# A change to a kernel

A Trainium2 kernel in raw Bass. Each change is traced through the code before it is run; then its result is given, and at the end why.

## The inputs

From the reference program:

~~~python
kernel_name = 'mk_decoder_postln_d1_seqx_r8_3276b5'
~~~

The reference program's inputs, by name, type and shape:

~~~text
x: float32 [8, 128, 128]
ctx_1024: float32 [8, 77, 128]
L0_attn_w_qkv: float32 [128, 384]
L0_attn_b_qkv: float32 [384]
L0_attn_w_out: float32 [128, 128]
L0_attn_b_out: float32 [128]
L0_xattn_Wq: float32 [128, 128]
L0_xattn_bq: float32 [128]
L0_xattn_Wk: float32 [128, 128]
L0_xattn_bk: float32 [128]
L0_xattn_Wv: float32 [128, 128]
L0_xattn_bv: float32 [128]
L0_xattn_Wo: float32 [128, 128]
L0_xattn_bo: float32 [128]
L0_ffn_gate_w: float32 [128, 8]
L0_ffn_w1: float32 [8, 128, 512]
L0_ffn_b1: float32 [8, 512]
L0_ffn_w2: float32 [8, 512, 128]
L0_ffn_b2: float32 [8, 128]
~~~

## The kernel

This version passes the check below. Parts that the changes do not touch are left out, as marked.

~~~python
from contextlib import ExitStack
import concourse.bass as bass
from concourse import mybir
F32 = mybir.dt.float32
I32 = mybir.dt.int32
U32 = mybir.dt.uint32
BF16 = mybir.dt.bfloat16
ACT = mybir.ActivationFunctionType
ALU = mybir.AluOpType
AX = mybir.AxisListType
P = 128
B, S, D = 8, 128, 128
H, HD = 16, 8
G, J = 4, 4
Q = 32
NQ = S // Q
W = 16
SK = 77
BAND = 32
E, FF = 8, 512
FC = FF // P
EPS = 1e-5
MASKED = -1e30
NB = B * S // P + E - 1
GATE, TOKEN = D, D + 1
RW = D + 2
NO_TOKEN = B * S
CAPACITY = B * S
SLOTS = E * CAPACITY + (E - 1) * P
PACK = 8
class Chain:
    pass
def build(nc, t, out, slots):
    with ExitStack() as ctx:
        def sb(name, shape, dt=F32):
            return ctx.enter_context(nc.sbuf_tensor(name, shape, dt))
        def sem(name):
            return ctx.enter_context(nc.semaphore(name))
        ps = ctx.enter_context(nc.psum_tensor("ps", [P, 8, 512], F32))
        bank = lambda i: ps[:, i, :]
        BACK, FEAT, AV, OUT = 4, 5, 6, 7
        PLACE, SPARE = 0, 2
        UNITS = 2 * B
# ... lines 44 to 63 left out
        before = sb("before", [P, P], BF16)
# ... lines 65 to 70 left out
        neg_half = sb("neg_half", [P, 4])
# ... lines 72 to 110 left out
        qx = sb("qx", [P, B, NQ, J, Q])
# ... lines 112 to 124 left out
        stats = sb("stats", [S, B, 6])
        mv = sb("mv", [S, B, 2])
        var_eps = sb("var_eps", [S, B])
        rstd = sb("rstd", [S, B])
        def attention(name, n_keys, scale, masked, at):
            c = Chain()
            c.n_keys, c.scale, c.masked, c.at = n_keys, scale, masked, at
# ... lines 132 to 189 left out
        self_.key_blocks = (1, 2, 0, 3)
        cross.sums = tuple((i, 3, NQ, 0) for i in range(3))
        cross.key_blocks = (0, 1, 2)
        self_.loads_v, cross.loads_v = ((0, 32), (1, 32), (2, 32), (3, 32)), ((0, 32), (1, 32), (2, SK - 64))
        s_x = [sem(f"s_x{half}") for half in range(2)]
        s_context = sem("s_context")
        s_context_t_ps = sem("s_context_t_ps")
        s_context_t = sem("s_context_t")
        shifted = sb("shifted", [P, B, E])
        exps = sb("exps", [P, B, E])
        ranked = sb("ranked", [P, B, E])
        top = sb("top", [P, B])
        top_rank = sb("top_rank", [P, B])
        sum_exps = sb("sum_exps", [P, B])
        rank = sb("rank", [P, E])
        rank_i = sb("rank_i", [P, E], I32)
        chosen = sb("chosen", [P, 2 * B, E], BF16)
        place = sb("place", [P, B, E])
        slot_f = sb("slot_f", [P, B])
        slot_of = sb("slot_of", [P, B], U32)
        reaches = sb("reaches", [1, E, B])
        n_blocks = sb("n_blocks", [1, E])
        gaps = sb("gaps", [1, E])
        below = sb("below", [1, E, E])
        end_block = sb("end_block", [1, E])
        ended = sb("ended", [1, 16, E])
        skipped = sb("skipped", [1, 16, E])
        n_skipped = sb("n_skipped", [1, 16])
        first_row = sb("first_row", [1, 16], I32)
        n_ended = sb("n_ended", [1, 16])
        digits = sb("digits", [1, 2, PACK])
        packs_f = sb("packs_f", [1, 2])
        packs = sb("packs", [1, 2], I32)
        vx_flat = vx[:].rearrange("p b c j w g -> p (b c j w g)")
        w1_all = vx_flat[:, 0:E * FF].rearrange("p (e f) -> p e f", e=E)
        w2_all = sb("w2_all", [P, E, FC, D])
        qx_flat = qx[:].rearrange("p b a j y -> p (b a j y)")
        xin = qx_flat[:, 0:NB * RW].rearrange("p (j r) -> p j r", j=NB)
        normed = qx_flat[:, NB * RW:NB * (RW + D)].rearrange("p (j r) -> p j r", j=NB)
        xin_t = av_all[:].rearrange("p b u s -> p (b u s)")[:, 0:NB * P].rearrange("p (j r) -> p j r", j=NB)
        hid = pt[:].rearrange("p n k -> p (n k)")[:, 0:2 * FC * P].rearrange("p (a c n) -> p a c n", a=2, c=FC)
        pad = sb("pad", [P, PACK, RW])
        gated = sb("gated", [P, 2, D])
        s_chosen = sem("s_chosen")
        s_rank_i = sem("s_rank_i")
        s_rank = sem("s_rank")
        s_logits_ps = sem("s_logits_ps")
        BATCHES = ((0, 4), (4, 6), (6, 8))
        s_top = sem("s_top")
        s_shifted = sem("s_shifted")
        s_ranked = sem("s_ranked")
        s_top_rank = sem("s_top_rank")
        s_exps = sem("s_exps")
        s_sums = sem("s_sums")
        s_token = sem("s_token")
        s_place_ps = sem("s_place_ps")
        s_placed = sem("s_placed")
        s_mine = sem("s_mine")
        s_slot_f = sem("s_slot_f")
        s_routed = sem("s_routed")
        s_reaches = sem("s_reaches")
        s_n_blocks = sem("s_n_blocks")
        s_gaps = sem("s_gaps")
        s_below = sem("s_below")
        s_end_block = sem("s_end_block")
        s_ended = sem("s_ended")
        s_skipped = sem("s_skipped")
        s_n_skipped = sem("s_n_skipped")
        s_first_row = sem("s_first_row")
        s_n_ended = sem("s_n_ended")
        s_digits = sem("s_digits")
        s_packs_f = sem("s_packs_f")
        s_packs = sem("s_packs")
        s_w1_all = sem("s_w1_all")
        s_w2_all = sem("s_w2_all")
        s_sorted = [sem(f"s_sorted{i}") for i in range(len(BATCHES))]
        s_xin_t_ps = sem("s_xin_t_ps")
        s_cur = sem("s_cur")
        s_up_ps = sem("s_up_ps")
        s_hid = sem("s_hid")
        s_down_ps = sem("s_down_ps")
        s_plus_b2 = sem("s_plus_b2")
        s_gated = sem("s_gated")
        s_fin_stats = sem("s_fin_stats")
        s_fin_mv = sem("s_fin_mv")
        s_fin_var = sem("s_fin_var")
        s_fin_rstd = sem("s_fin_rstd")
        s_fin = sem("s_fin")
        s_out = sem("s_out")
        s_xin = [sem(f"s_xin{j}") for j in range(NB)]
        s_xin_t = sem("s_xin_t")
        ROWS = B // 2
        CH = 2
        NCH = B // CH
        def spread_head(c, queue, half, j, s):
            for i, n in c.loads_v:
                queue.dma_start(vx[Q * j:Q * j + n, halves(half), i, j, :, :],
                                v_sb[Q * i:Q * i + n, halves(half), j, :, :]).then_inc(s, 16)
        halves = lambda half: slice(ROWS * half, ROWS * half + ROWS)
        pair = lambda n: 2 * (n % 2)
        of_pair = lambda k: slice(CH * k, CH * k + CH)
        PAIRS = 2 * NCH
        def expert(packed, j):
            return (packed[j // PACK] // E ** (j % PACK)) % E
        block = ctx.enter_context(nc.Block())
        @block.sync
        def _(sp):
            for half in range(2):
                sp.dma_start(x0[:, halves(half), :], t["x"][halves(half)].rearrange("b s d -> s b d")).then_inc(s_x[half], 16)
            b_qkv = t["L0_attn_b_qkv"]
            col = lambda v: v.rearrange("(p a) -> p a", a=1)
            row = lambda v: v.rearrange("(a d) -> a d", a=1).broadcast_to([P, D])
            for i, v in ((0, b_qkv[0:D]), (1, b_qkv[D:2 * D]), (4, b_qkv[2 * D:])):
                sp.dma_start(bias_cols[:, i:i + 1], col(v)).then_inc(s_small, 16)
            sp.dma_start(bias_rows[:, 0, :], row(t["L0_attn_b_out"])).then_inc(s_small, 16)
            sp.dma_start(w_out[:], t["L0_attn_w_out"]).then_inc(s_small, 16)
            sp.dma_start(context[:], t["ctx_1024"].rearrange("b s d -> s b d")).then_inc(s_context, 16)
            for i, n in enumerate(("Wq", "Wk", "Wv", "Wo")):
                sp.dma_start(w_cross[:, i, :], t["L0_xattn_" + n]).then_inc(s_w_cross, 16)
            for i, v in ((2, t["L0_xattn_bq"]), (3, t["L0_xattn_bk"]), (5, t["L0_xattn_bv"])):
                sp.dma_start(bias_cols[:, i:i + 1], col(v)).then_inc(s_w_late, 16)
            sp.dma_start(bias_rows[:, 1, :], row(t["L0_xattn_bo"])).then_inc(s_w_late, 16)
            sp.dma_start(b1_rows[:], t["L0_ffn_b1"].rearrange("e (c p) -> (e c) p", p=P)).then_inc(s_w_late, 16)
            sp.dma_start(gate_w[:], t["L0_ffn_gate_w"]).then_inc(s_w_late, 16)
            def spread_values(c, half, heads):
                sp.wait_ge(c.s_v_sb, half + 1)
                if not c.masked:
                    sp.wait_ge(s_av_ps, (half + 1) * B)
                for j in heads:
                    spread_head(c, sp, half, j, c.s_vx[half])
            sp.wait_ge(s_vx_zero, 2)
            spread_values(self_, 0, range(J - 1))
            spread_values(self_, 1, range(J))
            sp.dma_start(b2_all[:].rearrange("p e d -> p (e d)"),
                         t["L0_ffn_b2"].rearrange("(a e) d -> a (e d)", a=1).broadcast_to([P, E * D])).then_inc(s_b2_all, 16)
            def load_w2(first, after):
                sp.wait_ge(s_av_ps, after)
                sp.dma_start(w2_all[:, first:first + 2], t["L0_ffn_w2"][first:first + 2].rearrange("e (c p) d -> p e c d", p=P)).then_inc(s_w2_all, 16)
            load_w2(0, 4)
            load_w2(2, 6)
            spread_values(cross, 0, range(J))
            load_w2(4, 11)
            load_w2(6, 13)
            spread_values(cross, 1, range(J))
            sp.wait_ge(s_pad, 2)
            parts = slots.rearrange("(p n) r -> p (n r)", p=P)
            pads = pad[:].rearrange("p a r -> p (a r)")
            for first in range(0, SLOTS // P, PACK):
                end = min(first + PACK, SLOTS // P)
                sp.wait_ge(s_av_ps, UNITS + 2 + first // PACK)
                sp.dma_start(parts[:, first * RW:end * RW], pads[:, 0:(end - first) * RW]).then_inc(s_prefilled, 16)
            sp.wait_ge(s_av_ps, 2 * UNITS)
            sp.dma_start(w1_all, t["L0_ffn_w1"].rearrange("e d f -> d e f")).then_inc(s_w1_all, 16)
            sp.wait_ge(s_first_row, 1)
            row_of_block = lambda j: sp.value_load(first_row[0:1, j:j + 1], min_val=0, max_val=SLOTS - P)
            ahead = [row_of_block(j) for j in range(3)]
            for s_batch, (first, end) in zip(s_sorted, BATCHES):
                sp.wait_ge(s_batch, 16 * (end - first))
            for j in range(NB):
                row = ahead[j] if j < len(ahead) else row_of_block(j)
                sp.dma_start(xin[:, j, :], slots[bass.ds(row, P), :]).then_inc(s_xin[j], 16)
        @block.gpsimd
        def _(pool):
            g = nc.gpsimd
            g.memset(ones[:], 1.0).then_inc(s_ones, 1)
            g.iota(row_i[:], pattern=[[1, Q]], base=0, channel_multiplier=0).then_inc(s_iota, 1)
            pool.wait_ge(s_ones, 1)
            g.affine_select(out=ident[:], in_=ones[:], compare_op=ALU.is_equal, fill=0.0, base=0,
                            pattern=[[-1, P]], channel_multiplier=1).then_inc(s_ident, 1)
            for a, (at, _, n) in enumerate(self_.windows):
                last = g.iota(rel_i[:, at:at + n], pattern=[[1, n]], base=-Q if a else 0, channel_multiplier=0)
            last.then_inc(s_iota, 1)
            pool.wait_ge(s_iota, 2)
            g.tensor_copy(row_f[:], row_i[:]).then_inc(s_const, 1)
            g.tensor_copy(rel[:], rel_i[:]).then_inc(s_const, 1)
            g.memset(vx_flat[:, 0:4096], 0.0).then_inc(s_vx_zero, 1)
            g.memset(ones_bf[:], 1.0).then_inc(s_sort_half, 1)
            g.memset(wide[:], 1.0).then_inc(s_wide, 1)
            g.memset(neg_half[:], -0.5).then_inc(s_neg_half, 1)
            g.iota(rank_i[:], pattern=[[-1, E]], base=E, channel_multiplier=0).then_inc(s_rank_i, 1)
            g.iota(x2_rows[:, :, TOKEN:RW].bitcast(I32), pattern=[[S, B], [0, 1]], base=0, channel_multiplier=1).then_inc(s_token, 1)
            g.memset(pad[:, :, 0:TOKEN], 0.0).then_inc(s_pad, 1)
            g.iota(pad[:, :, TOKEN:RW].bitcast(I32), pattern=[[0, PACK], [0, 1]], base=NO_TOKEN, channel_multiplier=0).then_inc(s_pad, 1)
            g.memset(prob_x[:], 0.0).then_inc(s_pads, 1)
            g.iota(sizes_i[:], pattern=[[P, B]], base=0, channel_multiplier=0).then_inc(s_sort_half, 1)
# ... lines 375 to 380 left out
            last.then_inc(s_bases, 1)
            pool.wait_ge(s_rank_i, 1)
            g.tensor_copy(rank[:], rank_i[:]).then_inc(s_rank, 1)
            pool.wait_ge(s_same_row, 1)
            g.tensor_copy(twice_bf[:].rearrange("p (h y) -> p h y", h=2), same_row[:].unsqueeze(1).broadcast_to([P, 2, Q])).then_inc(s_twice_bf, 1)
            pool.wait_ge(s_sort_half, 4)
            g.affine_select(out=before[:], in_=ones_bf[:], compare_op=ALU.is_ge, fill=0.0, base=-1,
                            pattern=[[1, P]], channel_multiplier=-1).then_inc(s_sort, 1)
            g.tensor_copy(sizes[:], sizes_i[:]).then_inc(s_sort, 1)
            g.tensor_copy(blocks[:], blocks_i[:]).then_inc(s_sort, 1)
            g.affine_select(out=up_to[:], in_=up_to[:], compare_op=ALU.is_ge, fill=0.0, base=0,
                            pattern=[[1, E], [-1, E]], channel_multiplier=0).then_inc(s_sort, 1)
            pool.wait_ge(s_bases, 3)
            g.tensor_copy(bases[:], bases_i[:]).then_inc(s_sort, 1)
            g.tensor_copy(starts[:], starts_i[:]).then_inc(s_sort, 1)
            def residual():
                pool.wait_ge(self_.s_out_bias, 1)
                g.tensor_tensor(x_bo[:], x0[:], out_bias[:, 0, :].unsqueeze(1).broadcast_to([S, B, D]), ALU.add).then_inc(self_.s_x_bo, 1)
            def residual_pair(k):
                pool.wait_ge(cross.s_out_bias, 1)
                pool.wait_ge(s_normed, k + 1)
                g.tensor_tensor(x_bo[:, of_pair(k), :], x1[:, of_pair(k), :], out_bias[:, 1, :].unsqueeze(1).broadcast_to([S, CH, D]),
                                ALU.add).then_inc(cross.s_x_bo, 1)
            def power(n):
                pool.wait_ge(s_var_eps, n + 1)
                r = of_pair(n % NCH)
                g.tensor_tensor(rstd[:, r], var_eps[:, r], neg_half[:, 0:CH], ALU.pow).then_inc(s_rstd, 1)
            def queries(half):
                pool.wait_ge(self_.s_qn, half + 1)
                g.tensor_scalar(qx[:, halves(half), :, J - 1, :].rearrange("p b a y -> p (b a) y"),
                                qn[:, halves(half), :].rearrange("p b (a y) -> p (b a) y", y=Q),
                                head_mask[:, J - 1:J], 1.0, ALU.mult, ALU.mult).then_inc(self_.s_qx_pool, 1)
            def queries_pair(k):
                pool.wait_ge(cross.s_qn, k + 1)
                for j in range(J):
                    last = g.tensor_scalar(qx[:, of_pair(k), :, j, :].rearrange("p b a y -> p (b a) y"),
                                           qn[:, of_pair(k), :].rearrange("p b (a y) -> p (b a) y", y=Q),
                                           head_mask[:, j:j + 1], 1.0, ALU.mult, ALU.mult)
                last.then_inc(cross.s_qx_pool, 1)
            pool.wait_ge(s_head_mask, 1)
            queries(0)
            pool.wait_ge(s_vx_zero, 2)
            pool.wait_ge(self_.s_v_sb, 1)
            spread_head(self_, g, 0, J - 1, s_vx_last)
            queries(1)
            pool.wait_ge(s_pt, 2)
            residual()
            def sort_tiles(i):
                first, end = BATCHES[i]
                if i == 0:
                    pool.wait_ge(s_prefilled, 16 * -(-(SLOTS // P) // PACK))
                    pool.wait_ge(s_token, 1)
                pool.wait_ge(s_normed, NCH + end // CH)
                pool.wait_ge(s_routed, 2 * i + 2)
                for b in range(first, end):
                    g.indirect_dma_start(slots[:, :], bass.IndirectOffsetOnAxis(ap=slot_of[:, b:b + 1], axis=0), x2_rows[:, b, :], None).then_inc(s_sorted[i], 16)
            for n in range(PAIRS):
                power(n)
                if n >= 1 and n <= NCH:
                    queries_pair(n - 1)
                if n < NCH:
                    residual_pair(n)
                if n == PAIRS - 2:
                    sort_tiles(0)
            sort_tiles(1)
            sort_tiles(2)
            out_rows = out.rearrange("b s d -> (b s) d")
            def rows_out(j):
                pool.wait_ge(s_fin, j + 1)
                g.indirect_dma_start(out_rows, bass.IndirectOffsetOnAxis(ap=xin[:, j, TOKEN:RW].bitcast(U32), axis=0), normed[:, j, :], None,
                                     bounds_check=B * S - 1, oob_is_err=False).then_inc(s_out, 16)
            for j in range(NB):
                pool.wait_ge(s_fin_var, j + 1)
                g.tensor_tensor(rstd[:, j % 2:j % 2 + 1], var_eps[:, j % 2:j % 2 + 1], neg_half[:, 0:1], ALU.pow).then_inc(s_fin_rstd, 1)
                if j >= 1:
                    rows_out(j - 1)
            rows_out(NB - 1)
            pool.wait_ge(s_out, 16 * NB)
        @block.tensor
        def _(pe):
            mm, tr = nc.tensor.matmul, nc.tensor.transpose
            def project(w, x_t, half, n, to_bank, s):
                mm(bank(to_bank)[:, 0:ROWS * n], w, x_t[:, halves(half), 0:n], start=True, stop=True).then_inc(s, 1)
            def project_values(c, half, to_bank):
                by_rows = c.w[2].rearrange("p (g j d) -> p j d g", g=G, j=J)
                for i in range(ROWS):
                    last = mm(bank(to_bank)[0:c.n_keys, i * D:(i + 1) * D], c.kv_t[:, ROWS * half + i, 0:c.n_keys], by_rows,
                              start=True, stop=True)
                last.then_inc(c.s_v_ps, 1)
            def value_bias(c):
                mm(bank(OUT)[:, c.at * D:c.at * D + D], bias_cols[:, 4 + c.at:5 + c.at].broadcast_to([P, P]), c.w[3],
                   start=True, stop=True).then_inc(s_bias_ps, 1)
            def scores(m):
                c, n = chains[m // UNITS], m % UNITS
                b, half = divmod(n, 2)
                if m >= 2:
                    pe.wait_ge(s_prob, m - 1)
                if c.masked and n in (0, 2 * ROWS):
                    pe.wait_ge(c.s_qx_dve, b // ROWS + 1)
                    pe.wait_ge(c.s_qx_pool, b // ROWS + 1)
                    pe.wait_ge(c.s_kn, b // ROWS + 1)
                if not c.masked and n % (2 * CH) == 0:
                    pe.wait_ge(c.s_qx_pool, b // CH + 1)
                    if n == 0:
                        pe.wait_ge(c.s_kn, 2)
                rows = [slice(Q * (2 * half + i), Q * (2 * half + i) + Q) for i in range(2)]
                to = [bank(pair(m) + i) for i in range(2)]
                if c.masked:
                    for i in range(2):
                        for h in range(2):
                            mm(to[i][64 * h:64 * h + 64, 0:320], twice_bf[rows[i], :], band[rows[i], :], start=True, stop=False,
                               tile_position=(rows[i].start, 64 * h), skip_group_check=True)
                for a, (at, key, size) in enumerate(c.windows):
                    for i in range(2):
                        for h in range(2):
                            last = mm(to[i][64 * h:64 * h + 64, at:at + size], qx[rows[i], b, a, 2 * h:2 * h + 2, :].rearrange("p j y -> p (j y)"),
                                      c.kn[rows[i], b, key:key + size], start=not c.masked, stop=not c.masked or a == NQ - 1,
                                      tile_position=(rows[i].start, 64 * h), skip_group_check=True)
                last.then_inc(s_scores, 1)
            def values(m):
# ... lines 501 to 503 left out
                if n == 0:
                    pe.wait_ge(c.s_vx[0], 16 * (J - 1 if c.masked else J) * len(c.loads_v))
                if m == 0:
                    pe.wait_ge(s_vx_last, 16 * len(c.loads_v))
                if n == 2 * ROWS:
                    pe.wait_ge(c.s_vx[1], 16 * J * len(c.loads_v))
                if u == 0 and m >= 2:
                    pe.wait_ge(s_av, m // 2)
                size = 10 if c.masked else 3 * NQ
                blocks_of = pt[:, n % 4, 0:2 * size * Q].rearrange("p (g k y) -> p g k y", g=2, y=Q)
                for k, (i, (first, step, number, query)) in enumerate(zip(c.key_blocks, c.sums)):
                    for h in range(2):
                        o = bank(AV)[64 * h:64 * h + 64, u * S + query:u * S + query + number * Q]
                        last = mm(o, vx[:, b, i, :, :, 2 * u + h].rearrange("p j w -> p (j w)"), blocks_of[:, h, first:first + step * (number - 1) + 1:step, :],
                                  start=k == 0, stop=k == len(c.sums) - 1, tile_position=(0, 64 * h), skip_group_check=True)
                last.then_inc(s_av_ps, 1)
            def filler(b, n):
                for _ in range(n):
                    mm(bank(b), ones_bf[:], wide[:], start=True, stop=True)
            def back(n):
                if n == 0:
                    pe.wait_ge(cross.s_kn, 2)
                for i in range(CH):
                    pe.wait_ge(s_av, CH * n + i + 1)
                    for u in range(2):
                        at = i * 2 * S + u * S
                        last = tr(bank(BACK)[:, at:at + S], av_all[:, CH * (n % NCH) + i, u, :], ident[:])
                last.then_inc(s_back, 1)
            def features(n):
                pe.wait_ge(s_att, n + 1)
                for i in range(CH):
                    last = tr(bank(BACK)[:, i * S:(i + 1) * S], att[:, CH * (n % NCH) + i, :], ident[:])
                last.then_inc(s_att_t_ps, 1)
            def project_out(n):
                c, k = chains[n // NCH], n % NCH
                pe.wait_ge(c.s_x_bo, 1 if c.masked else k + 1)
                if n == 0:
                    pe.wait_ge(cross.s_v_sb, 1)
                mm(bank(OUT)[:, 0:CH * D], ident[:], x_bo[:, of_pair(k), :].rearrange("p b d -> p (b d)"), start=True, stop=False)
                pe.wait_ge(s_att_t, n + 1)
                for i in range(CH):
                    last = mm(bank(OUT)[:, i * D:(i + 1) * D], att_t[:, CH * k + i, :], c.w[3], start=False, stop=i == CH - 1)
                last.then_inc(s_out_ps, 1)
            def normed_features(n):
                c, k = chains[n // NCH], n % NCH
                pe.wait_ge(s_normed, n + 1)
                if n == 0:
                    pe.wait_ge(cross.s_v_sb, 2)
                elif n <= NCH:
                    pe.wait_ge(cross.s_qn, n)
                for i in range(CH):
                    last = tr(bank(FEAT)[:, i * S:(i + 1) * S], c.to[:, CH * k + i, :], ident[:])
                last.then_inc(s_feat_ps, 1)
            def next_queries(k):
                pe.wait_ge(s_feat, k + 1)
                mm(bank(FEAT)[:, CH * S:2 * CH * S], cross.w[0], xt[:, of_pair(k), :], start=True, stop=True).then_inc(cross.s_q_ps, 1)
            def gate(k):
                pe.wait_ge(s_feat, NCH + k + 1)
                for b in range(CH * k, CH * k + CH):
                    last = mm(bank(FEAT)[:, 2 * S + b * E:2 * S + (b + 1) * E], x2_t[:, b, :], gate_w[:], start=True, stop=True)
                last.then_inc(s_logits_ps, 1)
            def context_features():
                for half in range(2):
                    for i in range(ROWS):
                        last = tr(bank(BACK + half)[:, i * 96:i * 96 + SK], context[:, ROWS * half + i, :], ident[0:SK, 0:SK])
                    if half == 0:
                        last = tr(bank(BACK)[:, ROWS * 96:ROWS * 96 + E * FC], b1_rows[:], ident[0:E * FC, 0:E * FC])
                    last.then_inc(s_context_t_ps, 1)
            def keep_clock(b, n):
                for _ in range(n):
                    mm(bank(b)[:, 0:P], ones[:], ones[:], start=True, stop=True)
# ... lines 575 to 612 left out
            LAST_STEPS = (3, 1, 5, 4, 1, 0)
# ... lines 614 to 661 left out
            def features_of_block(j):
                pe.wait_ge(s_xin[j], 16)
                if j >= 2:
                    pe.wait_ge(s_xin_t, j - 1)
                tr(bank(6 + j % 2)[:, 0:P], xin[:, j, 0:D], ident[:]).then_inc(s_xin_t_ps, 1)
            def up(j, slot):
                pe.wait_ge(s_cur, j + 1)
                pe.wait_ge(s_xin_t, j + 1)
                for c in range(FC):
                    last = mm(bank(2 * slot + c // 2)[:, c % 2 * P:(c % 2 + 1) * P], w1_cur[:, slot, c * P:(c + 1) * P],
                              xin_t[:, j, :], start=True, stop=True)
                    if c % 2:
                        last.then_inc(s_up_ps, 1)
            def down(j, slot, first=False):
                e = expert(packed, j)
                if not first:
                    pe.wait_ge(s_gated, j - 1)
                for c in range(FC):
                    if c % 2 == 0:
                        pe.wait_ge(s_hid, 2 * j + c // 2 + 1)
                    last = mm(bank(4 + slot)[:, 0:D], hid[:, slot, c, :], w2_all[:, bass.ds(e, 1), c, :].rearrange("p a n -> p (a n)"),
                              start=c == 0, stop=c == FC - 1)
                last.then_inc(s_down_ps, 1)
# ... lines 685 to 700 left out
        def _(act):
            copy = lambda o, i: nc.scalar.activation(o, i, ACT.Copy)
            act.dma_start(w_qkv[:], t["L0_attn_w_qkv"]).then_inc(s_w_qkv, 16)
            def queries(half, from_bank):
                act.wait_ge(self_.s_q_ps, half + 1)
                if half == 0:
                    act.wait_ge(self_.s_q_bias, 1)
                nc.scalar.activation(qn[:, halves(half), :].rearrange("p b s -> p (b s)"), bank(from_bank), ACT.Identity,
                                     bias=self_.q_bias[:], scale=self_.scale).then_inc(self_.s_qn, 1)
            def next_queries(k):
                act.wait_ge(cross.s_q_ps, k + 1)
                if k == 0:
                    act.wait_ge(cross.s_q_bias, 1)
                nc.scalar.activation(qn[:, of_pair(k), :].rearrange("p b s -> p (b s)"), bank(FEAT)[:, CH * S:2 * CH * S], ACT.Identity,
                                     bias=cross.q_bias[:], scale=cross.scale).then_inc(cross.s_qn, 1)
            def values(c, half, from_bank):
                act.wait_ge(c.s_v_ps, half + 1)
                if half == 0 and c.masked:
                    act.wait_ge(s_v_ones, 1)
                if not c.masked:
                    act.wait_ge(self_.s_vx[half], 16 * (J - 1 + half) * len(self_.loads_v))
                    if half == 0:
                        act.wait_ge(s_vx_last, 16 * len(self_.loads_v))
                n = c.n_keys
                copy(v_sb[0:n, halves(half), :, 0:HD, :].rearrange("p b j d g -> p (b j) (d g)"),
                     bank(from_bank)[0:n, :].rearrange("p (n m) -> p n m", m=HD * G)).then_inc(c.s_v_sb, 1)
            def exponentials(m):
                c, n = chains[m // UNITS], m % UNITS
                act.wait_ge(s_mx, m + 1)
                if m >= 2:
                    act.wait_ge(s_pt, m - 1)
                for i in range(2):
                    for a, (at, _, size) in enumerate(c.windows):
                        o = c.prob[:, n % 2, i, at:at + size] if c.masked else c.prob[:, n % 2, i, a, 0:size]
                        last = nc.scalar.activation(o, bank(pair(m) + i)[:, at:at + size], ACT.Exp, bias=mx[:, m % 2, i, a:a + 1])
                last.then_inc(s_prob, 1)
            def read_values(b):
                act.wait_ge(s_av_ps, 2 * b + 2)
                copy(av_all[:, b % B].rearrange("p u s -> p (u s)"), bank(AV)[:, 0:2 * S]).then_inc(s_av, 1)
            def att_features(n):
                act.wait_ge(s_att_t_ps, n + 1)
                copy(att_t[:, of_pair(n % NCH), :].rearrange("p b s -> p (b s)"), bank(BACK)[:, 0:CH * S]).then_inc(s_att_t, 1)
            def normed_features(n):
                act.wait_ge(s_feat_ps, n + 1)
                to = xt if n < NCH else x2_t
                copy(to[:, of_pair(n % NCH), :].rearrange("p b s -> p (b s)"), bank(FEAT)[:, 0:CH * S]).then_inc(s_feat, 1)
            def exps_of_shifts(i):
                tiles = slice(*BATCHES[i])
                act.wait_ge(s_shifted, i + 1)
                nc.scalar.activation(exps[:, tiles, :], shifted[:, tiles, :], ACT.Exp).then_inc(s_exps, 1)
            def context_columns(half):
                act.wait_ge(s_context_t_ps, half + 1)
                copy(context_t[:, halves(half), 0:SK],
                     bank(BACK + half)[:, 0:ROWS * 96].rearrange("p (b s) -> p b s", s=96)[:, :, 0:SK]).then_inc(s_context_t, 1)
                if half == 0:
                    copy(b1_t[:], bank(BACK)[:, ROWS * 96:ROWS * 96 + E * FC]).then_inc(s_b1_sb, 1)
# ... lines 757 to 791 left out
            def block_features(j):
                act.wait_ge(s_xin_t_ps, j + 1)
                copy(xin_t[:, j, :], bank(6 + j % 2)[:, 0:P]).then_inc(s_xin_t, 1)
            def hidden(j, slot):
                for c in range(FC):
                    if c % 2 == 0:
                        act.wait_ge(s_up_ps, 2 * j + 1 + c // 2)
                    last = nc.scalar.activation(hid[:, slot, c, :], bank(2 * slot + c // 2)[:, c % 2 * P:(c % 2 + 1) * P], ACT.Gelu, bias=b1_cur[:, slot, c:c + 1])
                    if c % 2:
                        last.then_inc(s_hid, 1)
# ... lines 802 to 808 left out
        def _(dve):
            v = nc.vector
            def query_bias(c):
                v.tensor_scalar(c.q_bias[:], bias_cols[:, 2 * c.at:2 * c.at + 1], c.scale, None, ALU.mult).then_inc(c.s_q_bias, 1)
            def keys(c, half, from_bank):
                dve.wait_ge(c.s_k_ps, half + 1)
                n = c.n_keys
                v.tensor_scalar(c.kn[:, halves(half), 0:n], bank(from_bank)[:, 0:ROWS * n].rearrange("p (b s) -> p b s", b=ROWS),
                                bias_cols[:, 2 * c.at + 1:2 * c.at + 2], None, ALU.add).then_inc(c.s_kn, 1)
            def queries(half):
                dve.wait_ge(self_.s_qn, half + 1)
                for j in range(J - 1):
                    last = v.tensor_scalar(qx[:, halves(half), :, j, :].rearrange("p b a y -> p (b a) y"),
                                           qn[:, halves(half), :].rearrange("p b (a y) -> p (b a) y", y=Q),
                                           head_mask[:, j:j + 1], None, ALU.mult)
                last.then_inc(self_.s_qx_dve, 1)
            def output_bias(c):
                dve.wait_ge(s_bias_ps, 2)
                v.tensor_tensor(out_bias[:, c.at, :], bank(OUT)[:, c.at * D:c.at * D + D], bias_rows[:, c.at, :], ALU.add).then_inc(c.s_out_bias, 1)
            def maxima(m):
                c = chains[m // UNITS]
                dve.wait_ge(s_scores, m + 1)
                both = ps[:, pair(m):pair(m) + 2, :]
                to = mx[:, m % 2]
                if c.masked:
                    v.tensor_reduce(to[:, :, 1:3], both[:, :, 64:256].rearrange("p g (a k) -> p g a k", a=2), AX.X, ALU.max, negate=True)
                    v.tensor_reduce(to[:, :, 0:4:3], both.rearrange("p g (a k) -> p g a k", a=2)[:, :, :, 0:64], AX.X, ALU.max, negate=True).then_inc(s_mx, 1)
                else:
                    v.tensor_reduce(to, both[:, :, 0:NQ * SK].rearrange("p g (a k) -> p g a k", a=NQ), AX.X, ALU.max, negate=True).then_inc(s_mx, 1)
            def keys_first(m):
                c, n = chains[m // UNITS], m % UNITS
                dve.wait_ge(s_prob, m + 1)
                if m >= 4:
                    dve.wait_ge(s_av_ps, m - 3)
                size = 2 * 320 if c.masked else 2 * NQ * 96
                of = c.prob[:, n % 2].rearrange("p g k -> p (g k)") if c.masked else c.prob[:, n % 2].rearrange("p g a k -> p (g a k)")
                v.transpose(pt[:, n % 4, 0:size], of).then_inc(s_pt, 1)
            def normalise(n):
                dve.wait_ge(s_back, n + 1)
                r = of_pair(n % NCH)
                back = bank(BACK).rearrange("p (b h w) -> p b h w", b=CH, w=W)
                v.reciprocal(rden[:, r, :].unsqueeze(3), back[:, :, :, HD:HD + 1]).then_inc(s_rden, 1)
                dve.wait_ge(s_rden, n + 1)
                v.tensor_tensor(att[:, r, :].rearrange("p b (h d) -> p b h d", d=HD), back[:, :, :, 0:HD],
                                rden[:, r, :].unsqueeze(3).broadcast_to([S, CH, H, HD]), ALU.mult).then_inc(s_att, 1)
            def layer_stats(n):
                dve.wait_ge(s_out_ps, n + 1)
# ... lines 856 to 864 left out
                r = of_pair(n % NCH)
                v.tensor_scalar(var_eps[:, r].unsqueeze(2), mv[:, r, 1:2], EPS, None, ALU.add).then_inc(s_var_eps, 1)
            def layer_norm(n):
                to = chains[n // NCH].to
                dve.wait_ge(s_rstd, n + 1)
                for i in range(CH):
                    b = CH * (n % NCH) + i
                    last = v.tensor_scalar(to[:, b, :], bank(OUT)[:, i * D:(i + 1) * D], mv[:, b, 0:1], rstd[:, b:b + 1], ALU.subtract, ALU.mult)
                last.then_inc(s_normed, 1)
            def choose(i):
# ... lines 875 to 880 left out
                dve.wait_ge(s_top, i + 1)
                v.tensor_tensor(shifted[:, tiles, :], logits, per_token(top), ALU.subtract).then_inc(s_shifted, 1)
                dve.wait_ge(s_shifted, i + 1)
                if i == 0:
                    dve.wait_ge(s_rank, 1)
                v.scalar_tensor_tensor(ranked[:, tiles, :], shifted[:, tiles, :], 0.0, rank[:].unsqueeze(1).broadcast_to([P, n, E]),
                                       ALU.is_equal, ALU.mult).then_inc(s_ranked, 1)
                dve.wait_ge(s_ranked, i + 1)
                v.tensor_reduce(top_rank[:, tiles], ranked[:, tiles, :], AX.X, ALU.max).then_inc(s_top_rank, 1)
                dve.wait_ge(s_top_rank, i + 1)
                v.tensor_tensor(chosen[:, B + BATCHES[i][0]:B + BATCHES[i][1], :], ranked[:, tiles, :], per_token(top_rank), ALU.is_equal).then_inc(s_chosen, 1)
            def slots_of(i):
# ... lines 893 to 897 left out
                v.tensor_tensor(place[:, tiles, :], bank(PLACE)[:, 0:B * E].rearrange("p (b e) -> p b e", e=E)[:, tiles, :],
                                bases[:].unsqueeze(1).broadcast_to([P, n, E]), ALU.add).then_inc(s_placed, 1)
                dve.wait_ge(s_placed, i + 1)
                v.tensor_tensor(place[:, tiles, :], place[:, tiles, :], chosen[:, B + BATCHES[i][0]:B + BATCHES[i][1], :], ALU.mult).then_inc(s_mine, 1)
                dve.wait_ge(s_exps, i + 1)
                v.tensor_reduce(sum_exps[:, tiles], exps[:, tiles, :], AX.X, ALU.add).then_inc(s_sums, 1)
                dve.wait_ge(s_mine, i + 1)
                v.tensor_reduce(slot_f[:, tiles], place[:, tiles, :], AX.X, ALU.add).then_inc(s_slot_f, 1)
                dve.wait_ge(s_sums, i + 1)
                v.reciprocal(x2_rows[:, tiles, GATE:TOKEN], sum_exps[:, tiles].unsqueeze(2)).then_inc(s_routed, 1)
                dve.wait_ge(s_slot_f, i + 1)
                v.tensor_copy(slot_of[:, tiles], slot_f[:, tiles]).then_inc(s_routed, 1)
            def block_table():
# ... lines 911 to 914 left out
                dve.wait_ge(s_reaches, 1)
                v.tensor_reduce(n_blocks[:], reaches[:], AX.X, ALU.add).then_inc(s_n_blocks, 1)
                dve.wait_ge(s_n_blocks, 1)
                v.tensor_tensor(below[:], up_to[:], n_blocks[0:1, :].unsqueeze(1).broadcast_to([1, E, E]), ALU.mult).then_inc(s_below, 1)
                v.tensor_scalar(gaps[:], n_blocks[:], -float(P), float(CAPACITY), ALU.mult, ALU.add).then_inc(s_gaps, 1)
                dve.wait_ge(s_below, 1)
                v.tensor_reduce(end_block[:], below[:], AX.X, ALU.add).then_inc(s_end_block, 1)
                dve.wait_ge(s_end_block, 1)
                v.tensor_tensor(ended[:], blocks[0:1, :].unsqueeze(2).broadcast_to([1, 16, E]), each_block(end_block), ALU.is_ge).then_inc(s_ended, 1)
                dve.wait_ge(s_ended, 1)
                dve.wait_ge(s_gaps, 1)
                v.tensor_tensor(skipped[:], ended[:], each_block(gaps), ALU.mult).then_inc(s_skipped, 1)
                v.tensor_reduce(n_ended[:], ended[:], AX.X, ALU.add).then_inc(s_n_ended, 1)
                dve.wait_ge(s_skipped, 1)
                v.tensor_reduce(n_skipped[:], skipped[:], AX.X, ALU.add).then_inc(s_n_skipped, 1)
                dve.wait_ge(s_n_ended, 1)
                v.scalar_tensor_tensor(digits[:], n_ended[:].rearrange("p (a d) -> p a d", a=2), float(E - 1),
                                       weights[:].unsqueeze(1).broadcast_to([1, 2, PACK]), ALU.min, ALU.mult).then_inc(s_digits, 1)
                dve.wait_ge(s_n_skipped, 1)
                v.tensor_tensor(first_row[:], n_skipped[:], starts[:], ALU.add).then_inc(s_first_row, 1)
                dve.wait_ge(s_digits, 1)
                v.tensor_reduce(packs_f[:], digits[:], AX.X, ALU.add).then_inc(s_packs_f, 1)
                dve.wait_ge(s_packs_f, 1)
                v.tensor_copy(packs[:], packs_f[:]).then_inc(s_packs, 1)
# ... lines 939 to 943 left out
            dve.wait_ge(s_ident, 1)
            v.tensor_reduce(same_row[:], ident[:].rearrange("p (q y) -> p y q", y=Q), AX.X, ALU.add).then_inc(s_same_row, 1)
            v.tensor_reduce(head_mask[:], ident[:].rearrange("p (q j d) -> p j q d", q=4, d=HD), AX.XY, ALU.add).then_inc(s_head_mask, 1)
            dve.wait_ge(s_same_row, 1)
            dve.wait_ge(s_const, 2)
            v.tensor_tensor(row_hot[:], same_row[:], row_f[:], ALU.mult).then_inc(s_row_of, 1)
            dve.wait_ge(s_row_of, 1)
            v.tensor_reduce(row_of[:], row_hot[:], AX.X, ALU.add).then_inc(s_row_of, 1)
            dve.wait_ge(s_row_of, 2)
            v.tensor_scalar(rel[:], rel[:], row_of[:], None, ALU.subtract).then_inc(s_row_of, 1)
            dve.wait_ge(s_row_of, 3)
            v.tensor_tensor(rel[:], rel[:], rel[:], ALU.mult).then_inc(s_row_of, 1)
            dve.wait_ge(s_row_of, 4)
            v.tensor_scalar(band[:], rel[:], float(BAND * BAND), MASKED, ALU.is_gt, ALU.mult).then_inc(s_band, 1)
            dve.wait_ge(s_head_mask, 1)
            dve.wait_ge(s_small, 16 * 5)
# ... lines 960 to 963 left out
            keys(self_, 1, 5)
            maxima(1)
            for c in chains:
                output_bias(c)
            query_bias(cross)
            for m in range(2 * UNITS + 4):
                n, part = (m - 4) // 4, m % 4
                if m < 2 * UNITS:
                    keys_first(m)
                if m + 2 < 2 * UNITS:
                    maxima(m + 2)
                if m == 1:
                    queries(1)
                if m == 2:
                    for half in range(2):
                        keys(cross, half, BACK + half)
                if n >= 0 and part == 0:
                    normalise(n)
                if n >= 0 and part == 2:
                    layer_stats(n)
                if m == 2 * UNITS - 2:
                    choose(0)
                if m == 2 * UNITS - 1:
                    slots_of(0)
                if m == 2 * UNITS:
                    choose(1)
                if m == 2 * UNITS + 2:
                    slots_of(1)
                if n >= 0 and part == 3:
                    layer_norm(n)
            choose(2)
            slots_of(2)
            block_table()
            row = lambda a: a.rearrange("p a n -> p (a n)")
            def load_w1(j, slot):
                v.tensor_copy(w1_cur[:, slot, :], row(w1_all[:, bass.ds(expert(packed, j), 1), :]))
            def load_b1(j, slot):
                v.tensor_copy(b1_cur[:, slot, :], b1_t[:, bass.ds(expert(packed, j) * FC, FC)]).then_inc(s_cur, 1)
            def add_b2(j):
                dve.wait_ge(s_xin_t_ps, j + 1)
                v.scalar_tensor_tensor(xin[:, j, 0:D], row(b2_all[:, bass.ds(expert(packed, j), 1), :]), xin[:, j, GATE:TOKEN],
                                       xin[:, j, 0:D], ALU.mult, ALU.add).then_inc(s_plus_b2, 1)
            def block_out(j, slot, loads, first=False):
                if loads:
                    dve.wait_ge(s_up_ps, 2 * j + 2)
                    load_w1(j + 2, slot)
                if not first:
                    dve.wait_ge(s_fin_stats, j)
                    v.bn_aggr(mv[:, 1 - slot, :], stats[:, 1 - slot, :]).then_inc(s_fin_mv, 1)
                if loads:
                    dve.wait_ge(s_hid, 2 * j + 2)
                    load_b1(j + 2, slot)
                if not first:
                    variance(j - 1, 1 - slot)
                if loads:
                    add_b2(j + 2)
                dve.wait_ge(s_plus_b2, j + 1)
                dve.wait_ge(s_down_ps, j + 1)
                v.scalar_tensor_tensor(gated[:, slot, :], bank(4 + slot)[:, 0:D], xin[:, j, GATE:TOKEN], xin[:, j, 0:D],
                                       ALU.mult, ALU.add).then_inc(s_gated, 1)
                if not first:
                    normalise_block(j - 1, 1 - slot)
                dve.wait_ge(s_gated, j + 1)
                v.bn_stats(stats[:, slot, :], gated[:, slot, :]).then_inc(s_fin_stats, 1)
            def variance(j, slot):
                dve.wait_ge(s_fin_mv, j + 1)
                v.tensor_scalar(var_eps[:, slot:slot + 1], mv[:, slot, 1:2], EPS, None, ALU.add).then_inc(s_fin_var, 1)
            def normalise_block(j, slot):
                dve.wait_ge(s_fin_rstd, j + 1)
                v.tensor_scalar(normed[:, j, :], gated[:, slot, :], mv[:, slot, 0:1],
                                rstd[:, slot:slot + 1], ALU.subtract, ALU.mult).then_inc(s_fin, 1)
            dve.wait_ge(s_packs, 1)
            dve.wait_ge(s_w1_all, 16)
            dve.wait_ge(s_b2_all, 16)
            packed = [dve.value_load(packs[0:1, i:i + 1], min_val=0, max_val=E ** PACK - 1) for i in range(2)]
            for j in range(2):
                load_w1(j, j)
                load_b1(j, j)
            for j in range(2):
                add_b2(j)
            block_out(0, 0, loads=True, first=True)
            for j in range(1, NB):
                block_out(j, j % 2, loads=j + 2 < NB)
            dve.wait_ge(s_fin_stats, NB)
            v.bn_aggr(mv[:, 0, :], stats[:, 0, :]).then_inc(s_fin_mv, 1)
            variance(NB - 1, 0)
            normalise_block(NB - 1, 0)
_INS = ['x', 'ctx_1024', 'L0_attn_w_qkv', 'L0_attn_b_qkv', 'L0_attn_w_out', 'L0_attn_b_out', 'L0_xattn_Wq', 'L0_xattn_bq',
        'L0_xattn_Wk', 'L0_xattn_bk', 'L0_xattn_Wv', 'L0_xattn_bv', 'L0_xattn_Wo', 'L0_xattn_bo', 'L0_ffn_gate_w',
        'L0_ffn_w1', 'L0_ffn_b1', 'L0_ffn_w2', 'L0_ffn_b2']
def kernel(**inputs):
    import numpy as _np
    import concourse.bacc as _bacc
    from concourse import mybir as _mybir
    from concourse.bass_utils import run_bass_kernel_spmd as _run
    nc = _bacc.Bacc("TRN2", target_bir_lowering=False, num_devices=1)
    arrays, aps = {}, {}
    for name in _INS:
        a = _np.ascontiguousarray(inputs[name])
        arrays[f"in_{name}"] = a
        aps[name] = nc.dram_tensor(f"in_{name}", a.shape, _mybir.dt.from_np(a.dtype), kind="ExternalInput").ap()
    out = nc.dram_tensor("out_0", (B, S, D), F32, kind="ExternalOutput").ap()
    slots = nc.dram_tensor("slots", (SLOTS, RW), F32, kind="Internal").ap()
    build(nc, aps, out, slots)
    r = _run(nc, [arrays], core_ids=[0])
    return r.results[0]["out_0"]
~~~

## The check

Each version is built for the chip and then run in the instruction-level simulator with its race detector on. The run must end, and the outputs must be finite and agree with the reference within bounds. A version can fail by a data race, a semaphore race, a deadlock, NaN or inf, wrong values, a read of memory that it has not written, or a refusal by the build. The simulator fills memory that was never written with NaN and refuses most reads of bytes that still belong to an earlier tile.

## Change 1, to the kernel above

~~~diff
--- before.py
+++ after.py
@@ -229,7 +229,7 @@
         xin_t = av_all[:].rearrange("p b u s -> p (b u s)")[:, 0:NB * P].rearrange("p (j r) -> p j r", j=NB)
         hid = pt[:].rearrange("p n k -> p (n k)")[:, 0:2 * FC * P].rearrange("p (a c n) -> p a c n", a=2, c=FC)
         pad = sb("pad", [P, PACK, RW])
-        gated = sb("gated", [P, 2, D])
+        gated = sb("gated", [P, 4, D])
         s_chosen = sem("s_chosen")
         s_rank_i = sem("s_rank_i")
         s_rank = sem("s_rank")
@@ -289,6 +289,7 @@
         pair = lambda n: 2 * (n % 2)
         of_pair = lambda k: slice(CH * k, CH * k + CH)
         PAIRS = 2 * NCH
+        FINISHED = [(j, j + 1) for j in range(0, NB - 3, 2)] + [(j,) for j in range(NB - 3, NB)]
         def expert(packed, j):
             return (packed[j // PACK] // E ** (j % PACK)) % E
         block = ctx.enter_context(nc.Block())
@@ -449,11 +450,21 @@
                 pool.wait_ge(s_fin, j + 1)
                 g.indirect_dma_start(out_rows, bass.IndirectOffsetOnAxis(ap=xin[:, j, TOKEN:RW].bitcast(U32), axis=0), normed[:, j, :], None,
                                      bounds_check=B * S - 1, oob_is_err=False).then_inc(s_out, 16)
-            for j in range(NB):
-                pool.wait_ge(s_fin_var, j + 1)
-                g.tensor_tensor(rstd[:, j % 2:j % 2 + 1], var_eps[:, j % 2:j % 2 + 1], neg_half[:, 0:1], ALU.pow).then_inc(s_fin_rstd, 1)
-                if j >= 1:
-                    rows_out(j - 1)
+            def powers_of(i):
+                at = slice(FINISHED[i][0] % 4, FINISHED[i][0] % 4 + len(FINISHED[i]))
+                pool.wait_ge(s_fin_var, i + 1)
+                g.tensor_tensor(rstd[:, at], var_eps[:, at], neg_half[:, 0:len(FINISHED[i])], ALU.pow).then_inc(s_fin_rstd, 1)
+            for i in range(NB // 2 - 1):
+                powers_of(i)
+                if i >= 1:
+                    rows_out(2 * i - 1)
+                rows_out(2 * i)
+            powers_of(NB // 2 - 1)
+            rows_out(NB - 4)
+            powers_of(NB // 2)
+            rows_out(NB - 3)
+            powers_of(NB // 2 + 1)
+            rows_out(NB - 2)
             rows_out(NB - 1)
             pool.wait_ge(s_out, 16 * NB)
         @block.tensor
@@ -1003,35 +1014,44 @@
                 dve.wait_ge(s_xin_t_ps, j + 1)
                 v.scalar_tensor_tensor(xin[:, j, 0:D], row(b2_all[:, bass.ds(expert(packed, j), 1), :]), xin[:, j, GATE:TOKEN],
                                        xin[:, j, 0:D], ALU.mult, ALU.add).then_inc(s_plus_b2, 1)
-            def block_out(j, slot, loads, first=False):
+            def block_out(j, slot):
+                loads = j + 2 < NB
+                group = [i for i, js in enumerate(FINISHED) if js[-1] == j - 1]
                 if loads:
                     dve.wait_ge(s_up_ps, 2 * j + 2)
                     load_w1(j + 2, slot)
-                if not first:
-                    dve.wait_ge(s_fin_stats, j)
-                    v.bn_aggr(mv[:, 1 - slot, :], stats[:, 1 - slot, :]).then_inc(s_fin_mv, 1)
+                for i in group:
+                    aggregate(i)
                 if loads:
                     dve.wait_ge(s_hid, 2 * j + 2)
                     load_b1(j + 2, slot)
-                if not first:
-                    variance(j - 1, 1 - slot)
+                for i in group:
+                    variance(i)
                 if loads:
                     add_b2(j + 2)
                 dve.wait_ge(s_plus_b2, j + 1)
                 dve.wait_ge(s_down_ps, j + 1)
-                v.scalar_tensor_tensor(gated[:, slot, :], bank(4 + slot)[:, 0:D], xin[:, j, GATE:TOKEN], xin[:, j, 0:D],
+                v.scalar_tensor_tensor(gated[:, j % 4, :], bank(4 + slot)[:, 0:D], xin[:, j, GATE:TOKEN], xin[:, j, 0:D],
                                        ALU.mult, ALU.add).then_inc(s_gated, 1)
-                if not first:
-                    normalise_block(j - 1, 1 - slot)
+                for i in group:
+                    normalise_block(FINISHED[i][0], i)
+                for i, js in enumerate(FINISHED):
+                    if len(js) == 2 and js[1] == j - 2:
+                        normalise_block(js[1], i)
                 dve.wait_ge(s_gated, j + 1)
-                v.bn_stats(stats[:, slot, :], gated[:, slot, :]).then_inc(s_fin_stats, 1)
-            def variance(j, slot):
-                dve.wait_ge(s_fin_mv, j + 1)
-                v.tensor_scalar(var_eps[:, slot:slot + 1], mv[:, slot, 1:2], EPS, None, ALU.add).then_inc(s_fin_var, 1)
-            def normalise_block(j, slot):
-                dve.wait_ge(s_fin_rstd, j + 1)
-                v.tensor_scalar(normed[:, j, :], gated[:, slot, :], mv[:, slot, 0:1],
-                                rstd[:, slot:slot + 1], ALU.subtract, ALU.mult).then_inc(s_fin, 1)
+                v.bn_stats(stats[:, j % 4, :], gated[:, j % 4, :]).then_inc(s_fin_stats, 1)
+            def aggregate(i):
+                for j in FINISHED[i]:
+                    dve.wait_ge(s_fin_stats, j + 1)
+                    v.bn_aggr(mv[:, j % 4, :], stats[:, j % 4, :]).then_inc(s_fin_mv, 1)
+            def variance(i):
+                at = slice(FINISHED[i][0] % 4, FINISHED[i][0] % 4 + len(FINISHED[i]))
+                dve.wait_ge(s_fin_mv, FINISHED[i][-1] + 1)
+                v.tensor_scalar(var_eps[:, at].unsqueeze(2), mv[:, at, 1:2], EPS, None, ALU.add).then_inc(s_fin_var, 1)
+            def normalise_block(j, i):
+                dve.wait_ge(s_fin_rstd, i + 1)
+                v.tensor_scalar(normed[:, j, :], gated[:, j % 4, :], mv[:, j % 4, 0:1],
+                                rstd[:, j % 4:j % 4 + 1], ALU.subtract, ALU.mult).then_inc(s_fin, 1)
             dve.wait_ge(s_packs, 1)
             dve.wait_ge(s_w1_all, 16)
             dve.wait_ge(s_b2_all, 16)
@@ -1041,13 +1061,11 @@
                 load_b1(j, j)
             for j in range(2):
                 add_b2(j)
-            block_out(0, 0, loads=True, first=True)
-            for j in range(1, NB):
-                block_out(j, j % 2, loads=j + 2 < NB)
-            dve.wait_ge(s_fin_stats, NB)
-            v.bn_aggr(mv[:, 0, :], stats[:, 0, :]).then_inc(s_fin_mv, 1)
-            variance(NB - 1, 0)
-            normalise_block(NB - 1, 0)
+            for j in range(NB):
+                block_out(j, j % 2)
+            aggregate(len(FINISHED) - 1)
+            variance(len(FINISHED) - 1)
+            normalise_block(NB - 1, len(FINISHED) - 1)
 _INS = ['x', 'ctx_1024', 'L0_attn_w_qkv', 'L0_attn_b_qkv', 'L0_attn_w_out', 'L0_attn_b_out', 'L0_xattn_Wq', 'L0_xattn_bq',
         'L0_xattn_Wk', 'L0_xattn_bk', 'L0_xattn_Wv', 'L0_xattn_bv', 'L0_xattn_Wo', 'L0_xattn_bo', 'L0_ffn_gate_w',
         'L0_ffn_w1', 'L0_ffn_b1', 'L0_ffn_w2', 'L0_ffn_b2']
~~~

### Trace

1. Hunks in order.
   - `gated` grows from `[P, 2, D]` to `[P, 4, D]`, which is 1 KiB more per partition.
   - `FINISHED` is a new Python list of groups of blocks.
   - Pool: `powers_of(i)` does one `pow` per group on `rstd[:, at]` and `var_eps[:, at]`, counting `s_fin_var` and `s_fin_rstd` by group. The `rows_out` calls are rescheduled; each still waits on `s_fin` at `j + 1`.
   - DVE `block_out`: `aggregate`, `variance` and `normalise_block` run by group, and slots of `gated`, `stats`, `mv`, `rstd` and `var_eps` become `j % 4`.
   - DVE tail: a loop over all j, then the last group.

2. Constants. `NB = B * S // P + E - 1` is 8 + 7 = 15. `range(0, 12, 2)` gives (0,1), (2,3), (4,5), (6,7), (8,9), (10,11) as groups 0 to 5. The singles are (12,), (13,), (14,) as groups 6 to 8. So there are nine groups, and the last index is 8.

3. Pool loop by hand. `NB // 2 - 1` is 6.
   - i=0: power 0, row 0.
   - i=1: power 1, rows 1 and 2.
   - i=2: power 2, rows 3 and 4.
   - i=5: power 5, rows 9 and 10.
   - After the loop: power 6, row 11; power 7, row 12; power 8, rows 13 and 14.

   All 15 rows and nine powers are issued. `pool.wait_ge(s_out, 16 * NB)` therefore gets its 240.

4. DVE loop by hand, where `group` holds i with `js[-1] == j - 1`.
   - j=0 and j=1: no group.
   - j=2: group 0 aggregates blocks 0 and 1 (`s_fin_mv` 1, 2). `variance(0)` waits for `FINISHED[0][-1] + 1` = 2, then `normalise_block(0, 0)` runs.
   - j=3: no group; `js[1] == 1` gives `normalise_block(1, 0)`.
   - j=4: group 1, block 2. j=5: block 3.
   - j=12: group 5, block 10.
   - j=13: group 6, block 12, and also `js[1] == 11`, block 11.
   - j=14: group 7, block 13. Tail: group 8, block 14.

5. Can the counts deadlock? `normalise_block(0, 0)` at j=2 needs `s_fin_rstd` 1, from `powers_of(0)`, which needs `s_fin_var` 1, incremented earlier in the same `block_out`. At j=4, `powers_of(1)` stands behind row 0, which needs `s_fin` 1 from j=2. At j=12, `powers_of(5)` stands behind row 8, needing `s_fin` 9, and block 8 was normalised at j=10. At j=13, `powers_of(6)` stands behind row 10, needing `s_fin` 11, which block 10 supplies at j=12. At j=14, `powers_of(7)` stands behind row 11, needing `s_fin` 12, supplied at j=13. In the tail, `powers_of(8)` stands behind row 12, needing 13, also supplied at j=13. No cycle appears.

6. Are four slots enough for the rotated buffers? `gated[:, 1]` of block 1 is read at j=3 and rewritten at j=5, on the same DVE queue. `stats[:, 0]` of block 0 is aggregated at j=2 and rewritten at j=4. `mv[:, 0:2]` is rewritten at j=6, after the reads at j=2 and j=3. The Trainium skill describes the VectorE queue as strict FIFO; in addition, waits on `s_fin_rstd` and `s_gated` lie between these accesses.

7. Could `powers_of(2)` overwrite `rstd[:, 0:2]` while block 1 is being normalised? Pool has already passed `rows_out(2)`, whose wait is `s_fin` 3. Up to there the order of normalisations is 0, 1, 2, so block 1 has finished. At the end, power 6 writes slot 0 (last reader block 8), power 7 slot 1 (block 9), and power 8 slot 2 (block 10). Slot 3, which block 11 still needs, is left alone. For `var_eps`, DVE waits for the `s_fin_rstd` of group i-1 before `variance(i + 1)`, so pool's read is over.

8. Operands. `var_eps[:, at].unsqueeze(2)` is [P, n, 1], as is `mv[:, at, 1:2]`. Slices of 0:2, 2:4, 0:1, 1:2 and 2:3 fit `mv`, `stats`, `rstd` and `var_eps`, whose second size is B = 8. `neg_half` is [P, 4] and the slice needs at most 2. All of it is SBUF, so GpSimd is allowed to read it. The total SBUF use cannot be formed with lines left out, and the growth is 1 KiB.

9. Does the nth increment of `s_fin` still belong to block n-1? `rows_out(j)` relies on it: `pool.wait_ge(s_fin, j + 1)` is its guard for `normed[:, j, :]`. The normalisation order from step 4 is 0 (j=2), 1 (j=3), up to 9 (j=11), then 10 (j=12), giving `s_fin` 1 to 11 in order. At j=13 both loops act, in this code order:
   - `for i in group: normalise_block(FINISHED[i][0], i)` issues block 12, making `s_fin` 12.
   - `if len(js) == 2 and js[1] == j - 2: normalise_block(js[1], i)` issues block 11, making `s_fin` 13.

   The order is reversed there: 12 before 11.

10. What does pool do at that moment? After `powers_of(6)` comes `rows_out(NB - 4)`, that is `rows_out(11)`, waiting for `s_fin` 12. The increment by block 12 meets it. The gather source `normed[:, 11, :]` is written by the next DVE instruction, which only raises `s_fin` to 13. Does some other wait order them? Pool's prior waits are `s_fin_var` 7, raised before both normalisations, and `s_fin` 11 from block 10. Block 11's `normalise_block` waits only for `s_fin_rstd` 6, already met. Nothing orders the DVE write of `normed[:, 11, :]` before the DMA read.

11. Is it only an ordering fault? The DMA is issued from pool with descriptor generation (about 1 µs to first byte by the Trainium skill's DMA page), while the DVE write of 128 columns is short. The data may well be right by luck, but the pair is unordered on every schedule. `rows_out(12)` waits for 13, after block 12 in any case, and `rows_out(13)` for 14 at j=14, both sound.

12. Other places. `down` waits `s_gated` at j - 1, still one increment per block. `load_w1`, `load_b1` and `add_b2` keep their waits, with `loads` computed as `j + 2 < NB`, the same as before. For j=14 the bank 4 + 0 read waits `s_down_ps` 15. The parts of PE left out do not decide any of this.

13. Weighing. Deadlock, slot reuse and shapes close. The single fault is the swapped order at j=13: `rows_out(11)` is released by block 12's increment while `normed[:, 11, :]` is written by an instruction it never waits for. The race detector should report a data race there between the DVE write and the DMA read. Wrong values or NaN would need the DMA to win in time, and rank below it.

Verdict before the run: it fails with a data race (chance of passing: 4 in 100).

### Result

The version failed with a data race.

~~~text
RaceCondition: Single-core race (core 0)
READ(qx) without proper synchronization with prior op WRITE(qx) which is DVE instruction #328, but this READ is only synchronized with DVE instructions through #327. The current op is SDMA packets on SWDGE queue 0 (qPoolDynamic) engines 0,1,2,3,4,5,6,7,8,9,10,11,12,13,14,15 (#23 on engine 0).
Prior Instruction I-4003 : DVE TensorScalarPtr wait:S[s_fin_rstd]>=6 out=[dt.float32@qx_set+3358:[[4096, 128], [1, 128]]] in=[dt.float32@gated_set+384:[[512, 128], [1, 128]], dt.float32@mv_set+6:[[16, 128], [1, 1]], dt.float32@rstd_set+3:[[8, 128], [1, 1]]] op0=AluOpType.subtract reverse0=False op1=AluOpType.mult reverse1=False apply_transpose=False is_tensor_scalar_addr=False is_scalar_tensor_tensor=False is_tensor_tensor_scan=False negate_second_output=False  update:S[s_fin]++1
Current Instruction I-575 :  PL DMACopy out=[dt.float32@out_0_set:[[128, 1024], [1, 128]]] in=[dt.float32@qx_set+3358:[[4096, 128], [1, 128]], dt.uint32@qx_set+1559:[[4096, 128], [1, 1]], R[Pool_val_1023_573]] queue=qPoolDynamic mode=Copy oob_is_err=False cce_op=AluOpType.bypass single_packet=False ant_dge_precooked=False  update:S[s_out]+=16
~~~

## Trying a fix

Step 9 found this: at j=13 block 12 is normalised before block 11. The unsynchronised prior op is DVE #328 (I-4003), waiting `s_fin_rstd` >= 6 and reading `rstd_set+3`: block 11. Row 11's DMA I-575 is synchronised only through #327, block 12's increment.

~~~diff
--- before.py
+++ after.py
@@ -1034,9 +1034,9 @@
                 v.scalar_tensor_tensor(gated[:, j % 4, :], bank(4 + slot)[:, 0:D], xin[:, j, GATE:TOKEN], xin[:, j, 0:D],
                                        ALU.mult, ALU.add).then_inc(s_gated, 1)
-                for i in group:
-                    normalise_block(FINISHED[i][0], i)
                 for i, js in enumerate(FINISHED):
                     if len(js) == 2 and js[1] == j - 2:
                         normalise_block(js[1], i)
+                for i in group:
+                    normalise_block(FINISHED[i][0], i)
                 dve.wait_ge(s_gated, j + 1)
                 v.bn_stats(stats[:, j % 4, :], gated[:, j % 4, :]).then_inc(s_fin_stats, 1)
~~~

Only j=13 runs both loops, so only that order changes: block 11 raises `s_fin` to 12 and block 12 to 13, matching `rows_out(j)`. Block 11 needs `s_fin_rstd` 6, already required by block 10, so no new wait cycle arises. No count or buffer size changes. The remaining risk is a later race in the last groups, whose slots 0, 1 and 2 have been read by blocks 8, 9 and 10 before reuse. Chance of passing: 94 in 100.

The patched version passed the check.

The run confirms the order of normalisations and shows no second fault in the check; the patched version was not run on a chip. The patch cures the fault: `s_fin` 12 now comes from block 11 and 13 from block 12. It adds no wait and keeps the pairing, the four slots and pool's schedule. It gives up only block 12's place ahead of block 11.

## Why change 1 failed

The deciding rule comes from the code: `s_fin` is a bare count, and `rows_out(j)` takes `j + 1` to mean that blocks 0 to j are normalised. That holds only if `normalise_block` is issued in block order. The starting kernel normalised j - 1 in each `block_out` after the first, and block 14 after the loop. The Trainium skill's architecture page calls unsynchronised access by parallel engines a real hazard, so a chip could send stale rows.

The trace in hindsight. The forecast was right. Steps 9 and 10 decided it, by listing the normalisation order at j=13 and finding no other wait before `rows_out(11)`. The message confirms the pair that step 13 named. The patched version's pass supports steps 5 to 8 on deadlock, slot reuse and space as far as the check goes. No deciding step rested on left-out lines. Step 10 misnames the DMA as a gather: it reads `normed[:, 11, :]` plainly and scatters the rows into `out_rows`, which leaves the argument about the source unchanged.

To carry over. When per-item work is regrouped but the consumer still waits on a plain count at `j + 1`, list the producer's increments in issue order, above all where pairs give way to singles, and check that the nth increment still belongs to item n - 1.
